# A change to a kernel

A Trainium2 kernel in raw Bass. Each change is traced through the code before it is run; then its result is given, and at the end why.

## The inputs

From the reference program:

~~~python
kernel_name = 'mk_vit_tower_d1_tok_img512_r4_c966cf'
~~~

The reference program's inputs, by name, type and shape:

~~~text
x: float32 [64, 3, 224, 224]
L0_tok_W: float32 [128, 2352]
L0_tok_b: float32 [128]
L0_tok_class_token: float32 [1, 128]
L0_tok_pos_embed: float32 [65, 128]
L0_attn_Wq: float32 [128, 128]
L0_attn_bq: float32 [128]
L0_attn_Wk: float32 [128, 128]
L0_attn_bk: float32 [128]
L0_attn_Wv: float32 [128, 128]
L0_attn_bv: float32 [128]
L0_attn_Wo: float32 [128, 128]
L0_attn_bo: float32 [128]
L0_ffn_ln_scale: float32 [128]
L0_ffn_ln_bias: float32 [128]
L0_ffn_shared_in_w: float32 [512, 128]
L0_ffn_shared_out_w: float32 [128, 256]
L0_ffn_shared_out_b: float32 [128]
L0_ffn_expert_in_w: float32 [512, 128]
L0_ffn_expert_out_weight: float32 [8, 128, 256]
L0_ffn_expert_out_bias: float32 [8, 128]
L0_ffn_group_gate_w: float32 [2, 128]
L0_ffn_expert_gate_w: float32 [8, 128]
L0_ffn_group_bias: float32 [2]
L0_ffn_expert_bias: float32 [8]
~~~

## The kernel

This version passes the check below. Parts that the changes do not touch are left out, as marked.

~~~python
from contextlib import ExitStack
import numpy as np
import concourse.bass as bass
from concourse import mybir
F32 = mybir.dt.float32
ALU = mybir.AluOpType
ACT = mybir.ActivationFunctionType
AX = mybir.AxisListType
IMAGES, CHANNELS, SIDE, GRID = 64, 3, 224, 8
PATCH = SIDE // GRID
NPATCH = GRID * GRID
SEQ = NPATCH + 1
D = 128
IN_D = CHANNELS * PATCH * PATCH
NMAIN = IN_D // 128
NTAIL = IN_D - NMAIN * 128
GROUP_IMAGES = 8
GROUPS = IMAGES // GROUP_IMAGES
TOK = GROUP_IMAGES * NPATCH
TILES = TOK // 128
HEADS, DH = 8, 16
HP = HEADS // 2
H = 256
HC = H // 128
EXPERTS, EG = 8, 4
NGATE = 2 + EXPERTS
# ... lines 27 to 48 left out
        self.sem = ctx.enter_context(nc.semaphore(name))
        self.per = per
def need(engine, event, g, k=None):
    value = event.per * g + (event.per if k is None else k)
    if isinstance(value, int) and value <= 0:
        return
    engine.wait_ge(event.sem, value)
def vit_tower(nc, A, out):
    ctx = ExitStack()
    with ctx:
# ... lines 59 to 82 left out
        w_in = sb("w_in", [128, 2, 2 * H])
        w_gate = sb("w_gate", [128, NGATE])
        gate_b = sb("gate_b", [128, NGATE])
# ... lines 86 to 116 left out
        probs_t = [sb(f"probs_t{i}", [128, 512]) for i in range(2)]
# ... lines 118 to 123 left out
        h2 = [sb(f"h2_{i}", [128, TOK]) for i in range(2)]
# ... lines 125 to 129 left out
        z_t = sb("z_t", [128, TOK])
        cls_scores = sb("cls_scores", [128, IMAGES // 2 * HEADS])
        g_logit = sb("g_logit", [128, TILES, 2])
        e_logit = sb("e_logit", [128, TILES * 2, EG])
# ... lines 134 to 147 left out
        silu = [sb(f"silu{i}", [128, TOK]) for i in range(2)]
        hidden = [sb(f"hidden{i}", [128, HC, TOK]) for i in range(2)]
# ... lines 150 to 193 left out
        scores = ps("scores", [128, 2, 512])
        B0 = ps("B0", [128, 512])
        B1 = ps("B1", [128, 512])
        O = ps("O", [128, 512])
        C0 = ps("C0", [128, 512])
        C1 = ps("C1", [128, 512])
# ... lines 200 to 211 left out
        qt_full, q_done = ev("qt_full"), ev("q_done", 2)
        v_full, v_done = ev("v_full"), ev("v_done", 2)
        s_full, max_done, sub_done = ev("s_full", TILES), ev("max_done", TILES), ev("sub_done", TILES)
        exp_done, psum_done = ev("exp_done", 2 * TILES), ev("psum_done", TILES)
        sum_done, rec_done = ev("sum_done", 2), ev("rec_done", 2)
        pt_full, pt_done, pv_full = ev("pt_full", TILES), ev("pt_done", TILES), ev("pv_full", TILES)
# ... lines 218 to 223 left out
        z_done, zt_full, zt_done = ev("z_done", TILES), ev("zt_full"), ev("zt_done")
        g_full, shift_done, rexp_done = ev("g_full"), ev("shift_done"), ev("rexp_done")
        route_step, comb_done, count_done = ev("route_step", 17), ev("comb_done"), ev("count_done")
        cnt_full, cnt_done = ev("cnt_full"), ev("cnt_done")
        ina_full, inb_full = ev("ina_full", 4), ev("inb_full", 4)
        silu_done, hid_done = ev("silu_done", 4), ev("hid_done", 4)
        sh_full, ysh_done = ev("sh_full"), ev("ysh_done")
        e_full, prod_done = ev("e_full", 2 * TILES), ev("prod_done", 2 * TILES)
# ... lines 232 to 240 left out
        rest_loads = [(wq[:, :], A["wq"]), (wk[:, :], A["wk"]), (wv[:, :], A["wv"]), (wo[:, :], A["wo"]),
                      (bk_col[:, :], A["bk_col"]), (bv_col[:, :], A["bv_col"]),
                      (bq_row[:, :], A["bq_row"].to_broadcast([128, D])),
                      (bk_row[:, :], A["bk_row"].to_broadcast([128, D])),
                      (bo_row[:, :], A["bo_row"].to_broadcast([128, D])),
                      (cls_row[:, :], A["cls_row"].to_broadcast([128, D])),
                      (pos0_row[:, :], A["pos0_row"].to_broadcast([128, D])),
                      (ln_scale[:, :], A["ln_scale"]), (ln_bias[:, :], A["ln_bias"]),
                      (w_in[:, :, :], A["w_in"]), (w_gate[:, 0:2], A["w_gate_g"]), (w_gate[:, 2:NGATE], A["w_gate_e"]),
                      (gate_b[:, 0:2], A["gate_b_g"].to_broadcast([128, 2])),
                      (gate_b[:, 2:NGATE], A["gate_b_e"].to_broadcast([128, EXPERTS])),
# ... lines 252 to 254 left out
        def groups(engine, body):
            body(0, 0)
            body(1, 1)
            with engine.Fori(2, GROUPS - 3, 2) as g:
                body(g, 0)
                body(g + 1, 1)
            body(GROUPS - 2, 0)
            body(GROUPS - 1, 1)
        def has_next(g):
            return not (isinstance(g, int) and g == GROUPS - 1)
        def has_last(g):
            return not (isinstance(g, int) and g == 0)
# ... lines 267 to 272 stand in the diff
            def load_x(g):
                for i, (a, b) in enumerate(PIECES):
                    need(sp, x_used, g - 1, i + 1)
                    src = A["x_main"][bass.ds(g, 1), :, a:b, :].rearrange("g p j t -> (g p) j t")
                    sp.dma_start(x_main[:, a:b, :], src).then_inc(x_in[i].sem, 16)
# ... lines 278 to 285 left out
            for dst, src in first_loads[:1]:
                sp.dma_start(dst, src).then_inc(w_first.sem, 16)
            load_x(0)
            for dst, src in rest_loads[14:]:
                sp.dma_start(dst, src).then_inc(w_rest.sem, 16)
            def body(g, par):
                if has_next(g):
                    load_x(g + 1)
                if has_last(g):
                    store(g - 1)
            groups(sp, body)
            store(GROUPS - 1)
            need(sp, yout_done, GROUPS)
            sp.dma_start(out[:, 0, :], y_out[0:IMAGES, 0:D]).then_inc(stored.sem, 16)
            sp.wait_ge(stored.sem, 32 * GROUPS + 16)
        @block.tensor
        def _(pe):
            mm = nc.tensor.matmul
# ... lines 304 to 322 left out
            def to_natural(g):
                need(pe, hT_done, g)
                need(pe, h2_done, g - 1)
                transposes(B0, [h_t[:, t * 128:(t + 1) * 128] for t in range(TILES)]).then_inc(nat_full.sem, 1)
            def normed_t(g):
                need(pe, hn_done, g)
                need(pe, zt_done, g - 1)
                transposes(B1, [hn_nat[:, t * 128:(t + 1) * 128] for t in range(TILES)]).then_inc(hnt_full.sem, 1)
            def k_proj(g):
                need(pe, hnt_done, g)
                mm(B1[:, :], wk[:, :], hn_t[:, :], start=True, stop=True).then_inc(k_full.sem, 1)
            def q_proj(g):
                for t in range(TILES):
                    last = mm(B0[:, t * D:(t + 1) * D], hn_t[:, t * 128:(t + 1) * 128], wq[:, :], start=True, stop=True)
                last.then_inc(q_full.sem, 1)
            def k_sums(g):
                need(pe, kt_done, g)
                need(pe, o1_done, g - 1)
                for t in range(TILES):
                    last = mm(O[:, t * 16:(t + 1) * 16], k_t[:, t * 128:(t + 1) * 128], k_sel[:, :], start=True, stop=True)
                last.then_inc(ks_full.sem, 1)
            def v_proj(g):
                need(pe, qraw_done, g)
                for t in range(TILES):
                    last = mm(B0[:, t * D:(t + 1) * D], hn_t[:, t * 128:(t + 1) * 128], wv[:, :], start=True, stop=True)
                last.then_inc(v_full.sem, 1)
            def q_transpose(g):
                need(pe, qn_done, g)
                need(pe, kbd_done, g)
                transposes(B1, [q_nat[:, t * 128:(t + 1) * 128] for t in range(TILES)]).then_inc(qt_full.sem, 1)
# ... lines 353 to 359 stand in the diff
                    b = 2 * p + b2
                    last = mm(scores[:, b2, 0:HP * SEQ], q_mask[:, b, :, :].rearrange("p e n -> p (e n)"),
                              k_bd[:, b, :, :].rearrange("p h m -> p (h m)"), start=True, stop=True)
# ... lines 363 to 377 stand in the diff
                if p == 0:
                    need(pe, v_done, g)
                    need(pe, cscore_done, g)
                elif p == 2:
                    need(pe, o1_done, g, 2)
                for hp in range(HP):
                    c = (p % 2) * 256 + hp * 64
                    pair = v_bd[:, bass.ds(g * TILES + p, 1), hp, :, :].rearrange("p a b c -> p (a b c)")
                    last = mm(O[:, c:c + 64], probs_t[p % 2][:, hp * 128:(hp + 1) * 128], pair, start=True, stop=True)
# ... lines 387 to 392 stand in the diff
                need(pe, ot_done, g)
                need(pe, pt_done, g)
                for t in range(TILES):
                    last = mm(B0[:, t * D:(t + 1) * D], attn_t[:, t * 128:(t + 1) * 128], wo[:, :],
                              start=True, stop=True)
                last.then_inc(y_full.sem, 1)
            def z_transpose(g):
                need(pe, z_done, g)
                transposes(B1, [z_nat[:, t * 128:(t + 1) * 128] for t in range(TILES)]).then_inc(zt_full.sem, 1)
            def gates(g, tiles, rows):
                need(pe, zt_done, g)
                need(pe, prod_done, g - 1)
                for t in range(tiles):
                    last = mm(C0[0:rows, t * NGATE:(t + 1) * NGATE], z_t[:, t * 128:t * 128 + rows], w_gate[:, :],
                              start=True, stop=True)
# ... lines 408 to 423 stand in the diff
                last.then_inc(cnt_full.sem, 1)
            def shared_out(g, t, rows, final):
                if t == 0:
                    need(pe, hid_done, g)
                    need(pe, cnt_done, g)
                cols = slice(t * 128, t * 128 + rows)
                dst = C0[0:rows, t * D:(t + 1) * D]
                for c in range(HC):
                    mm(dst, hidden[0][:, c, cols], w_sout[:, c, :], start=(c == 0), stop=False)
                last = mm(dst, count_t[:, cols], out_bias[:, :], start=False, stop=True)
                if final:
                    last.then_inc(sh_full.sem, 1)
            def expert(g, u, rows):
                t, half = u // 2, u % 2
                if u == 1:
                    need(pe, ysh_done, g)
                elif u >= 2:
                    need(pe, prod_done, g, u - 1)
                dst = (C1, C0)[half]
                for c in range(HC):
                    last = mm(dst[0:rows, :], hidden[1][:, c, t * 128:t * 128 + rows],
                              w_eout[:, c, half * EG:(half + 1) * EG, :].rearrange("p e d -> p (e d)"),
                              start=(c == 0), stop=(c == HC - 1))
                last.then_inc(e_full.sem, 1)
            pe.wait_ge(w_first.sem, FIRST)
            patch(0, 0, NMAIN + 1)
            pe.wait_ge(w_rest.sem, REST)
            pe.wait_ge(hcls_step.sem, 4)
            nc.tensor.transpose(B1[:, 0:128], hn_cls[:, :], ident).then_inc(cpe.sem, 1)
            pe.wait_ge(cact.sem, 1)
            mm(O[:, 0:128], hn_cls_t[:, :], wq[:, :], start=True, stop=True)
            mm(O[:, 128:256], hn_cls_t[:, :], wk[:, :], start=True, stop=True)
            mm(O[:, 256:384], hn_cls_t[:, :], wv[:, :], start=True, stop=True)
            mm(O[:, 384:512], bv_col[:, 0:1].to_broadcast([128, 128]), wo[:, :], start=True, stop=True)\
# ... lines 458 to 460 left out
            nc.tensor.transpose(C0[:, 0:128], k_cls[:, :], ident)
            nc.tensor.transpose(C0[:, 128:256], qn_cls[:, :], ident).then_inc(cpe.sem, 1)
            normed_t(0)
            def body(g, par):
                nxt, last = has_next(g), has_last(g)
# ... lines 466 to 475 stand in the diff
                    ffn_in(g - 1, 0, TOK)
                    ffn_in(g - 1, 1, TOK)
                q_transpose(g)
# ... lines 479 to 533 stand in the diff
            gates(L, TILES, 128)
            need(pe, cscore_done, L)
            for half in range(2):
                last = nc.tensor.transpose(O[:, half * 128:(half + 1) * 128],
                                           cls_scores[:, half * 128:(half + 1) * 128], ident)
            last.then_inc(tpe.sem, 1)
            ffn_in(L, 0, TOK)
            ffn_in(L, 1, TOK)
            ffn_in(L, 2, TOK)
            ffn_in(L, 3, TOK)
            pe.wait_ge(tdve.sem, 11)
            for half in range(2):
                last = nc.tensor.transpose(B0[:, half * 128:(half + 1) * 128],
                                           tc_prob[:, 2 * half:2 * half + 2, :].rearrange("p b m -> p (b m)"), ident)
            last.then_inc(tpe.sem, 1)
            counts(L, TILES, 128)
            for t in range(TILES):
                shared_out(L, t, 128, t == TILES - 1)
            for u in range(6):
                expert(L, u, 128)
            pe.wait_ge(tdve.sem, 14)
            pe.wait_ge(tpool.sem, 1)
            mm(O[:, 0:IMAGES], v_cls_rows[:, :], tc_pcc_bd[:, :, :, :].rearrange("p a b c -> p (a b c)"),
               start=True, stop=False, skip_group_check=True)
            for pair in range(IMAGES // 2):
                last = mm(O[:, 2 * pair:2 * pair + 2], tc_pv[:, pair, :], const[:, C_B2:C_B2 + 2],
# ... lines 560 to 563 left out
            mm(B0[0:IMAGES, 0:D], tc_attn_t[:, :], wo[:, :], start=True, stop=True).then_inc(tpe.sem, 1)
# ... lines 565 to 576 left out
        def _(act):
            def go(dst, src, func=ACT.Copy, **kw):
                return nc.scalar.activation(dst, src, func, **kw)
            def natural(g, par):
                need(act, nat_full, g)
                need(act, hbo_done, g - 2)
                go(h_nat[par][:, :], B0[:, :]).then_inc(nat_done.sem, 1)
            def normed_t(g):
                need(act, hnt_full, g)
                go(hn_t[:, :], B1[:, :]).then_inc(hnt_done.sem, 1)
            def k_plain(g):
                need(act, k_full, g)
                go(k_t[:, :], B1[:, :], ACT.Relu, bias=bk_col[:, 0:1]).then_inc(kt_done.sem, 1)
            def q_masked(g):
                need(act, qt_full, g)
                for e in range(2):
                    go(q_mask[:, :, e, :], B1[:, :].rearrange("p (b n) -> p b n", n=NPATCH),
                       scale=const[:, C_PAR + e:C_PAR + e + 1]).then_inc(q_done.sem, 1)
            def v_blocks(g):
                need(act, v_full, g)
                for b2 in range(2):
                    r = slice(64 * b2, 64 * b2 + 64)
                    go(v_bd[r, bass.ds(g * TILES, TILES), :, b2, :], B0[r, :].rearrange("p (a h c) -> p a h c", h=HP, c=32))\
                        .then_inc(v_done.sem, 1)
            def k_blocks(g):
                need(act, k_full, g)
                for hp in range(HP):
                    r = slice(32 * hp, 32 * hp + 32)
                    go(k_bd[r, :, hp, 0:NPATCH], B1[r, :].rearrange("p (b m) -> p b m", m=NPATCH), ACT.Relu,
                       bias=bk_col[r, 0:1])\
                        .then_inc(kbd_done.sem, 1)
            def exps(g, p):
                need(act, sub_done, g, p + 1)
# ... lines 610 to 612 left out
                go(probs[p % 2][:, :, :].rearrange("p h (b m) -> p h b m", b=2),
                   shift[p % 2][:, :, :, 0:NPATCH].rearrange("p b h m -> p h b m"), ACT.Exp).then_inc(exp_done.sem, 1)
                go(exp_cls[:, p], shift[p % 2][:, :, :, NPATCH].rearrange("p b h -> p h b"), ACT.Exp)\
                    .then_inc(exp_done.sem, 1)
            def probs_out(g, p):
# ... lines 618 to 624 stand in the diff
            def z_out(g, n):
                need(act, zt_full, g)
                need(act, inb_full, g - 1)
                go(z_t[:, 0:n], B1[:, 0:n], ACT.Identity, scale=ln_scale[:, 0:1], bias=ln_bias[:, 0:1])\
                    .then_inc(zt_done.sem, 1)
            def route_exp(g, tiles, rows):
                need(act, shift_done, g)
                go(e_exp[0:rows, 0:2 * tiles, :], e_shift[0:rows, 0:2 * tiles, :], ACT.Exp).then_inc(rexp_done.sem, 1)
# ... lines 633 to 639 stand in the diff
            for dst, src in first_loads[1:]:
                act.dma_start(dst, src).then_inc(w_first.sem, 16)
            for dst, src in rest_loads[:14]:
                act.dma_start(dst, src).then_inc(w_rest.sem, 16)
            act.wait_ge(cpe.sem, 1)
            go(hn_cls_t[:, :], B1[:, 0:128]).then_inc(cact.sem, 1)
            natural(0, 0)
            act.wait_ge(cpe.sem, 3)
            go(k_cls_t[:, :], C0[:, 0:1]).then_inc(cact.sem, 1)
            go(qn_cls_t[:, :], C0[:, 128:129]).then_inc(cact.sem, 1)
            act.wait_ge(pool_init.sem, POOL_INIT)
            act.wait_ge(cact.sem, 3)
            for hp in range(HP):
                r = slice(32 * hp, 32 * hp + 32)
                go(k_bd[r, :, hp, NPATCH:SEQ], k_cls_t[r, 0:1].unsqueeze(2).to_broadcast([32, GROUP_IMAGES, 1]))\
                    .then_inc(cact.sem, 1)
            normed_t(0)
            def body(g, par):
# ... lines 658 to 665 stand in the diff
                    silus(g - 1, 1, TOK)
                q_masked(g)
                if last:
# ... lines 669 to 687 stand in the diff
            route_exp(L, TILES, 128)
            act.wait_ge(tdve.sem, 4)
            go(tc_exp[:, :, :], tc_shift[:, :, :], ACT.Exp).then_inc(tact.sem, 1)
            go(tc_cc_exp[:, :], tc_cc[:, :], ACT.Exp).then_inc(tact.sem, 1)
            for k in range(4):
                silus(L, k, TOK)
            act.wait_ge(tpe.sem, 2)
            go(tc_prob_t[:, :], B0[:, 0:256]).then_inc(tact.sem, 1)
            counts_out(L, TOK)
            act.wait_ge(tpe.sem, 3)
            go(tc_attn_t[:, :], O[:, 0:IMAGES]).then_inc(tact.sem, 1)
            z_out(GROUPS, IMAGES)
            route_exp(GROUPS, 1, IMAGES)
            for k in range(4):
                silus(GROUPS, k, IMAGES)
            counts_out(GROUPS, IMAGES)
        @block.vector
        def _(dve):
            v = nc.vector
            def bcast(ap, n):
                return ap.unsqueeze(len(ap.shape)).to_broadcast(list(ap.shape) + [n])
            def moments(src, stats, m, var, scale, offset, bn_done, step, var_done, g, tiles, rows):
                r, T = slice(0, rows), slice(0, tiles)
                for t in range(tiles):
                    v.bn_stats(stats[r, t, :], src[r, t * 128:(t + 1) * 128]).then_inc(bn_done.sem, 1)
                need(dve, bn_done, g, tiles)
                v.tensor_tensor(m[r, 1, T], stats[r, T, 1], stats[r, T, 4], ALU.add).then_inc(step.sem, 1)
                v.tensor_tensor(m[r, 2, T], stats[r, T, 1], stats[r, T, 4], ALU.subtract).then_inc(step.sem, 1)
                v.tensor_tensor(m[r, 3, T], stats[r, T, 2], stats[r, T, 5], ALU.add).then_inc(step.sem, 1)
                need(dve, step, g, 2)
                v.tensor_scalar(m[r, 0, T], m[r, 1, T], 0.5, None, ALU.mult).then_inc(step.sem, 1)
# ... lines 719 to 721 left out
                v.tensor_tensor(m[r, 5, T], m[r, 3, T], m[r, 4, T], ALU.add).then_inc(step.sem, 1)
                need(dve, step, g, 6)
                v.tensor_scalar(var[r, T], m[r, 5, T], scale / D, offset, ALU.mult, ALU.add).then_inc(var_done.sem, 1)
# ... lines 725 to 729 left out
            def tokens(g):
                need(dve, acc_full, g)
                v.scalar_tensor_tensor(h_t[:, :].rearrange("p (b n) -> p b n", n=NPATCH),
                                       acc[:, :].rearrange("p (b n) -> p b n", n=NPATCH), tok_b[:, 0:1],
                                       pos_t[:, :].unsqueeze(1).to_broadcast([128, GROUP_IMAGES, NPATCH]),
                                       ALU.add, ALU.mult).then_inc(hT_done.sem, 1)
# ... lines 736 to 746 left out
            def q_norm(g):
                need(dve, ks_full, g)
                sums = O[:, 0:TILES * 16].rearrange("p (t n) -> p t n", n=16)
                v.tensor_scalar(q_sum_eps[:, :, :], sums[:, :, 0:HEADS], ATTN_EPS, None, ALU.add).then_inc(ks_step.sem, 1)
# ... lines 751 to 760 left out
            def row_maxes(g, p):
# ... lines 762 to 766 left out
                v.tensor_tensor(shift[p % 2][:, :, :, :], s, bcast(row_max[p % 2][:, :, :], SEQ), ALU.subtract)\
                    .then_inc(sub_done.sem, 1)
            def row_sums(g, p):
                need(dve, exp_done, g, 2 * p + 2)
                v.tensor_reduce(patch_sum[:, p], probs[p % 2][:, :, :].rearrange("p h (b m) -> p h b m", b=2), AX.X,
                                ALU.add).then_inc(psum_done.sem, 1)
# ... lines 773 to 782 left out
            def attn_scale(g, half):
                need(dve, pv_full, g, 2 * half + 2)
                need(dve, rec_done, g, half + 1)
                o = O[:, :].rearrange("p (a b e d) -> p a b e d", a=8, b=2, e=2)
                for e in range(2):
                    r = slice(64 * e, 64 * e + 64)
                    rec = row_rec[r, 2 * half:2 * half + 2].rearrange("p a h b -> p (a h) b")
                    v.tensor_tensor(attn_patch[half][r], o[r, :, :, e, :], bcast(rec, DH), ALU.mult)\
                        .then_inc(o1_done.sem, 1)
            def attn_sum(g, half):
# ... lines 793 to 797 left out
                dst = attn_nat[:, 2 * half:2 * half + 2].rearrange("p a h e d -> p (a h) e d")
                for b2 in range(2):
                    for e in range(2):
                        o, r = slice(64 * b2, 64 * b2 + 64), slice(64 * e, 64 * e + 64)
                        v.tensor_tensor(dst[o, :, e, :], attn_patch[half][r, :, b2, :], cls[r, :, b2, :], ALU.add)\
                            .then_inc(attn_done.sem, 1)
            def residual(g, par):
                need(dve, y_full, g)
                need(dve, hbo_done, g)
                v.tensor_tensor(h2[par][:, :], B0[:, :], h_bo[:, :], ALU.add).then_inc(h2_done.sem, 1)
            def norm2(g, src, tiles, rows):
                need(dve, h2_done, g)
                moments(src, stats2, mv2, var2, 1.0 + LN_EPS, LN_EPS * LN_EPS, bn2_done, mv2_step, var2_done, g, tiles,
# ... lines 811 to 831 stand in the diff
                need(dve, rexp_done, g - 1)
                v.tensor_tensor(e_shift[r, 0:S], e_logit[r, 0:S], bcast(e_max[r, 0:S], EG), ALU.subtract)\
                    .then_inc(shift_done.sem, 1)
                lj = e_logit[r, 0:S].unsqueeze(2).to_broadcast([rows, S, EG, EG])
                ge = e_ge[r, 0:S].rearrange("p s (i j) -> p s i j", j=EG)
                chained(v.tensor_tensor(ge, lj, bcast(e_logit[r, 0:S], EG), ALU.is_ge))
                chained(v.tensor_tensor(e_ge[r, 0:S], e_ge[r, 0:S],
                                        const[r, C_TRI:C_TRI + 16].unsqueeze(1).to_broadcast([rows, S, 16]), ALU.mult))
                chained(v.tensor_reduce(e_row[r, 0:S], ge, AX.X, ALU.add))
                chained(v.tensor_reduce(e_col[r, 0:S], ge.rearrange("p s i j -> p s j i"), AX.X, ALU.add))
                chained(v.tensor_tensor(e_top[r, 0:S], e_row[r, 0:S], e_col[r, 0:S], ALU.subtract))
                chained(v.tensor_tensor(e_row[r, 0:S], e_top[r, 0:S],
                                        const[r, C_THR:C_THR + EG].unsqueeze(1).to_broadcast([rows, S, EG]), ALU.is_lt))
                cnt = count[r, 0:T, 0:EXPERTS].rearrange("p t (a e) -> p t a e", e=EG)
# ... lines 846 to 851 stand in the diff
                chained(v.tensor_tensor(e_keep[r, 0:T], ex, count[r, 0:T, 0:EXPERTS], ALU.mult))
                chained(v.tensor_tensor(e_group[r, 0:T].rearrange("p t (a e) -> p t a e", e=EG),
                                        e_exp[r, 0:S].rearrange("p (t a) e -> p t a e", a=2), bcast(g_sel[r, 0:T], EG),
                                        ALU.mult))
                chained(v.tensor_reduce(e_den[r, 0, 0:T], e_keep[r, 0:T], AX.X, ALU.add))
                chained(v.tensor_reduce(e_den[r, 1, 0:T], e_group[r, 0:T], AX.X, ALU.add))
                chained(v.scalar_tensor_tensor(e_den[r, 2, 0:T], e_den[r, 1, 0:T], 1e-8, e_den[r, 0, 0:T],
                                               ALU.mult, ALU.add))
                chained(v.reciprocal(e_den[r, 3, 0:T], e_den[r, 2, 0:T]))
                v.tensor_tensor(comb[r, 0:T], e_keep[r, 0:T], bcast(e_den[r, 3, 0:T], EXPERTS), ALU.mult)\
                    .then_inc(comb_done.sem, 1)
                assert n == route_step.per, n
            def hidden_mul(g, k, n):
# ... lines 865 to 871 stand in the diff
                v.tensor_tensor(y_shared[0:rows, 0:tiles * D], C0[0:rows, 0:tiles * D], src[0:rows, 0:tiles * D], ALU.add)\
                    .then_inc(ysh_done.sem, 1)
            def weigh(g, u, rows):
                t, half = u // 2, u % 2
                need(dve, e_full, g, u + 1)
                if u == 0:
                    need(dve, comb_done, g)
                if half == 0:
                    if t >= 2:
                        need(dve, tree1_done, g, t - 1)
                    else:
                        need(dve, tree1_done, g - 1)
                src = (C1, C0)[half]
                v.tensor_tensor(prod[t % 2][0:rows, half, :].rearrange("p (e d) -> p e d", d=D),
                                src[0:rows, :].rearrange("p (e d) -> p e d", d=D),
                                bcast(comb[0:rows, t, half * EG:(half + 1) * EG], D), ALU.mult).then_inc(prod_done.sem, 1)
            def output(g, tiles, rows):
                need(dve, ysh_done, g)
                need(dve, tree_done, g, tiles)
                need(dve, stored, g - 1)
                v.tensor_tensor(y_out[0:rows, 0:tiles * D], y_shared[0:rows, 0:tiles * D],
                                routed[0:rows, 0:tiles].rearrange("p t d -> p (t d)"), ALU.add).then_inc(yout_done.sem, 1)
            dve.wait_ge(w_first.sem, FIRST)
            dve.wait_ge(w_rest.sem, REST)
            v.tensor_tensor(h_cls[:, :], cls_row[:, :], pos0_row[:, :], ALU.mult).then_inc(hcls_step.sem, 1)
# ... lines 897 to 907 left out
            v.tensor_tensor(q_cls_raw[:, :], O[:, 0:128], bq_row[:, :], ALU.add).then_inc(cdve.sem, 1)
            v.tensor_tensor(k_cls_raw[:, :], O[:, 128:256], bk_row[:, :], ALU.add).then_inc(cdve.sem, 1)
# ... lines 910 to 914 left out
            v.tensor_reduce(k_cls_sum[:, 0:8], kv, AX.X, ALU.add).then_inc(cdve.sem, 1)
            dve.wait_ge(cdve.sem, 6)
            v.tensor_scalar(k_cls_sum[:, 8:16], k_cls_sum[:, 0:8], ATTN_EPS, None, ALU.add).then_inc(cdve.sem, 1)
# ... lines 918 to 920 left out
            v.tensor_tensor(qn_cls[:, :].rearrange("p (h d) -> p h d", d=DH),
                            q_cls[:, :].rearrange("p (h d) -> p h d", d=DH), bcast(k_cls_sum[:, 16:24], DH),
                            ALU.mult).then_inc(cdve.sem, 1)
            v.tensor_copy(v_cls[:, :], O[:, 256:384]).then_inc(cdve.sem, 1)
            v.tensor_tensor(bo2[:, :], O[:, 384:512], bo_row[:, :], ALU.add).then_inc(cdve.sem, 1)
            dve.wait_ge(cdve.sem, 11)
            for e in range(2):
                r = slice(64 * e, 64 * e + 64)
                v.tensor_copy(v_cls_hp[r], v_cls[r].rearrange("p (h e d) -> p h e d", e=2, d=DH)[:, :, e, :])\
                    .then_inc(cdve.sem, 1)
            v.tensor_tensor(cc_mul[:, :], qn_cls[:, :], k_cls[:, :], ALU.mult).then_inc(cdve.sem, 1)
            v.tensor_tensor(v_cls_rows[:, :], v_cls[:, :], const[:, C_HMASK:C_HMASK + 128], ALU.mult)\
                .then_inc(cdve.sem, 1)
            v.tensor_tensor(h_cls_bo[:, :], h_cls[:, :], bo2[:, :], ALU.add).then_inc(cdve.sem, 1)
            dve.wait_ge(cdve.sem, 16)
            v.tensor_reduce(cc_row[:, :], cc_mul[:, :].rearrange("p (h d) -> p h d", d=DH), AX.X, ALU.add)\
                .then_inc(cdve.sem, 1)
            dve.wait_ge(cdve.sem, 17)
            v.tensor_tensor(cc_pick[:, :], cc_row[:, :], const[:, C_HROW:C_HROW + 8], ALU.mult).then_inc(cdve.sem, 1)
            dve.wait_ge(cdve.sem, 18)
            dve.wait_ge(cact.sem, 3)
            v.tensor_scalar(k_sel[:, HEADS:16], const[:, C_HEAD:C_HEAD + HEADS], qn_cls_t[:, 0:1], None, ALU.mult)\
                .then_inc(cdve.sem, 1)
            v.tensor_reduce(cc_col[:, :], cc_pick[:, :], AX.X, ALU.add).then_inc(cdve.sem, 1)
            norm1(0, 0)
# ... lines 946 to 954 stand in the diff
                    hidden_mul(g - 1, 2, TOK)
                    hidden_mul(g - 1, 3, TOK)
# ... lines 957 to 974 stand in the diff
                residual(g, par)
                norm2(g, h2[par], TILES, 128)
                if nxt:
                    tokens(g + 1)
# ... lines 979 to 994 stand in the diff
            dve.wait_ge(tdve.sem, 1)
            v.tensor_scalar(tc_max[:, :], tc_max0[:, :], cc_col[:, 0:1], None, ALU.max).then_inc(tdve.sem, 1)
            dve.wait_ge(tdve.sem, 2)
            v.tensor_tensor(tc_shift[:, :, :], s, bcast(tc_max[:, :], NPATCH), ALU.subtract).then_inc(tdve.sem, 1)
            v.tensor_scalar(tc_cc[:, :], tc_max[:, :], -1.0, cc_col[:, 0:1], ALU.mult, ALU.add).then_inc(tdve.sem, 1)
            hidden_mul(L, 0, TOK)
            dve.wait_ge(tact.sem, 2)
            v.tensor_reduce(tc_sum[:, 0, :], tc_exp[:, :, :], AX.X, ALU.add).then_inc(tdve.sem, 1)
            dve.wait_ge(tdve.sem, 5)
            v.tensor_tensor(tc_sum[:, 1, :], tc_sum[:, 0, :], tc_cc_exp[:, :], ALU.add).then_inc(tdve.sem, 1)
# ... lines 1005 to 1007 left out
            v.tensor_tensor(tc_pcc[:, :], tc_cc_exp[:, :], tc_sum[:, 2, :], ALU.mult).then_inc(tdve.sem, 1)
            dve.wait_ge(tdve.sem, 8)
            for half in range(2):
                v.tensor_tensor(tc_pcc_bd[:, half],
                                tc_pcc[:, 2 * half:2 * half + 2].unsqueeze(1).to_broadcast([128, 16, 2]),
                                bcast(const[:, C_PMASK:C_PMASK + 16], 2), ALU.mult).then_inc(tdve.sem, 1)
            v.tensor_tensor(tc_prob[:, :, :], tc_exp[:, :, :], bcast(tc_sum[:, 2, :], NPATCH), ALU.mult)\
                .then_inc(tdve.sem, 1)
            hidden_mul(L, 1, TOK)
            hidden_mul(L, 2, TOK)
            hidden_mul(L, 3, TOK)
            dve.wait_ge(tact.sem, 3)
            v.tensor_tensor(tc_pv[0:64, :, :].rearrange("p a (h d) -> p (a h) d", d=DH)[:, 0:128].rearrange("p (a e) d -> p a e d", e=2),
                            v_bd[0:64, 0:16, :, 0, :].rearrange("p a h (e d) -> p (a h) e d", e=2),
                            bcast(tc_prob_t[0:64, 0:128].rearrange("p (a e) -> p a e", e=2), DH), ALU.mult)\
                .then_inc(tdve.sem, 1)
            shared_add(L, h2[1], TILES, 128)
            weigh(L, 0, 128)
            weigh(L, 1, 128)
            v.tensor_tensor(tc_pv[0:64, :, :].rearrange("p a (h d) -> p (a h) d", d=DH)[:, 128:256].rearrange("p (a e) d -> p a e d", e=2),
                            v_bd[0:64, 16:32, :, 0, :].rearrange("p a h (e d) -> p (a h) e d", e=2),
                            bcast(tc_prob_t[0:64, 128:256].rearrange("p (a e) -> p a e", e=2), DH), ALU.mult)\
                .then_inc(tdve.sem, 1)
            v.tensor_copy(tc_sum[:, 0, :], tc_sum[:, 2, :]).then_inc(tdve.sem, 1)
            for u in range(2, 7):
                weigh(L, u, 128)
            dve.wait_ge(tpe.sem, 4)
            v.tensor_tensor(h2[0][0:IMAGES, 0:D], B0[0:IMAGES, 0:D], h_cls_bo[0:IMAGES, :], ALU.add)\
                .then_inc(h2_done.sem, 1)
# ... lines 1037 to 1043 stand in the diff
            weigh(GROUPS, 0, IMAGES)
            weigh(GROUPS, 1, IMAGES)
            output(GROUPS, 1, IMAGES)
        @block.gpsimd
        def _(pool):
# ... lines 1049 to 1052 left out
            def norm_scale2(g, tiles, rows):
                need(pool, var2_done, g)
                q.tensor_tensor(rstd2[0:rows, 0:tiles], var2[0:rows, 0:tiles], neg_half[0:rows, 0:tiles], ALU.pow)\
                    .then_inc(rstd2_done.sem, 1)
            def bias_residual(g, par):
# ... lines 1058 to 1060 left out
                q.tensor_tensor(h_bo[:, :].rearrange("p (t d) -> p t d", d=D),
                                h_nat[par][:, :].rearrange("p (t d) -> p t d", d=D),
                                bo2[:, :].unsqueeze(1).to_broadcast([128, TILES, D]), ALU.add).then_inc(hbo_done.sem, 1)
            def class_value(g, half):
                need(pool, rec_done, g, half + 1)
                need(pool, attn_done, g - 1, 4 * half + 4)
                pair = slice(2 * half, 2 * half + 2)
                q.tensor_tensor(p_cls[half][:, :, :, :], exp_cls[:, pair],
                                row_rec[:, pair], ALU.mult).then_inc(pcls_done.sem, 1)
# ... lines 1070 to 1075 left out
            def expert_sum(g, t, rows):
# ... lines 1077 to 1080 left out
                q.tensor_tensor(tree[i][r, :], prod[i][r, 0, :], prod[i][r, 1, :], ALU.add).then_inc(tree1_done.sem, 1)
# ... lines 1082 to 1095 left out
            q.tensor_scalar(cls_var[:, :], cls_mv[:, 1:2], LN_EPS, None, ALU.add).then_inc(cpow_step.sem, 1)
# ... lines 1097 to 1100 left out
            def body(g, par):
                nxt, last = has_next(g), has_last(g)
# ... lines 1103 to 1116 left out
            L = GROUPS - 1
            pool.wait_ge(tact.sem, 3)
            q.tensor_tensor(tc_pv[64:128, :, :].rearrange("p a (h e d) -> p (a h) e d", e=2, d=DH),
                            v_bd[64:128, :, :, 1, :].rearrange("p a h (e d) -> p (a h) e d", e=2),
                            tc_prob_t[64:128, :].rearrange("p (a e) -> p a e", e=2).unsqueeze(3)
                            .to_broadcast([64, 128, 2, DH]), ALU.mult).then_inc(tpool.sem, 1)
# ... lines 1123 to 1177 left out
~~~

## The check

Each version is built for the chip and then run in the instruction-level simulator with its race detector on. The run must end, and the outputs must be finite and agree with the reference within bounds. A version can fail by a data race, a semaphore race, a deadlock, NaN or inf, wrong values, a read of memory that it has not written, or a refusal by the build. The simulator fills memory that was never written with NaN and refuses most reads of bytes that still belong to an earlier tile.

## Change 1, to the kernel above

~~~diff
--- before.py
+++ after.py
@@ -267,6 +267,10 @@
         def out_rows(g, b2):
             rows = out.rearrange("(g t b) n d -> g b n t d", t=TILES, b=2)
             return rows[bass.ds(g, 1), b2, 1:SEQ, :, :].rearrange("g n t d -> (g n) t d")
+        def prob_bank(p):
+            return (B0, B1, B0, B0)[p]
+        def ffn_banks(k):
+            return (C0, C1) if k % 2 == 0 else (scores[:, 0, :], scores[:, 1, :])
         block = ctx.enter_context(nc.Block())
         @block.sync
         def _(sp):
@@ -353,7 +357,8 @@
             def score(g, p):
                 if p == 0:
                     need(pe, q_done, g)
-                    need(pe, sub_done, g - 1)
+                    if has_last(g):
+                        need(pe, hid_done, g - 1)
                 else:
                     need(pe, sub_done, g, p)
                 for b2 in range(2):
@@ -363,15 +368,13 @@
                 last.then_inc(s_full.sem, 1)
             def prob_transpose(g, p):
                 need(pe, exp_done, g, 2 * p + 2)
-                dst = (B0, B0, B1, B0)[p]
+                dst = prob_bank(p)
                 if p == 0:
                     need(pe, v_done, g)
                 elif p == 1:
-                    need(pe, pt_done, g, 1)
-                elif p == 2 and has_last(g):
-                    need(pe, cnt_done, g - 1)
-                elif p == 3:
-                    need(pe, pt_done, g, 2)
+                    need(pe, q_done, g)
+                else:
+                    need(pe, pt_done, g, (1, 3)[p - 2])
                 transposes(dst, [probs[p % 2][:, hp, :] for hp in range(HP)]).then_inc(pt_full.sem, 1)
             def prob_v(g, p):
                 need(pe, pt_done, g, p + 1)
@@ -387,6 +390,9 @@
                 last.then_inc(pv_full.sem, 1)
             def attn_transpose(g):
                 need(pe, attn_done, g)
+                need(pe, pt_done, g, 2)
+                if has_last(g):
+                    need(pe, cnt_done, g - 1)
                 transposes(B1, [attn_nat[:, t].rearrange("p h e d -> p (h e d)") for t in range(TILES)])\
                     .then_inc(ot_full.sem, 1)
             def out_proj(g):
@@ -408,16 +414,24 @@
                 last.then_inc(g_full.sem, 1)
             def ffn_in(g, k, n):
                 net, c = k // 2, k % 2
+                a_bank, b_bank = ffn_banks(k)
                 if k == 0:
                     need(pe, route_step, g, 2)
+                    need(pe, prod_done, g - 1)
+                elif k == 1:
+                    need(pe, sub_done, g)
                 else:
-                    need(pe, hid_done, g, k)
-                mm(C0[:, 0:n], w_in[:, net, c * 128:(c + 1) * 128], z_t[:, 0:n], start=True, stop=True)\
+                    need(pe, hid_done, g, k - 1)
+                mm(a_bank[:, 0:n], w_in[:, net, c * 128:(c + 1) * 128], z_t[:, 0:n], start=True, stop=True)\
                     .then_inc(ina_full.sem, 1)
-                mm(C1[:, 0:n], w_in[:, net, H + c * 128:H + (c + 1) * 128], z_t[:, 0:n], start=True, stop=True)\
+                mm(b_bank[:, 0:n], w_in[:, net, H + c * 128:H + (c + 1) * 128], z_t[:, 0:n], start=True, stop=True)\
                     .then_inc(inb_full.sem, 1)
             def counts(g, tiles, rows):
                 need(pe, count_done, g)
+                if isinstance(g, int) and g >= GROUPS - 1:
+                    need(pe, zt_done, g)
+                else:
+                    need(pe, pt_done, g + 1, 2)
                 for t in range(tiles):
                     last = nc.tensor.transpose(B1[0:EXPERTS + 1, t * 128:t * 128 + rows], count[0:rows, t, :],
                                                ident[0:rows, 0:rows])
@@ -466,10 +480,10 @@
                 def fill(j0, j1):
                     if nxt:
                         patch(g + 1, j0, j1)
-                if last:
-                    gates(g - 1, TILES, 128)
                 k_proj(g)
                 q_proj(g)
+                if last:
+                    gates(g - 1, TILES, 128)
                 k_sums(g)
                 v_proj(g)
                 if last:
@@ -479,55 +493,57 @@
                 if last:
                     ffn_in(g - 1, 2, TOK)
                     ffn_in(g - 1, 3, TOK)
+                fill(0, 1)
                 score(g, 0)
-                fill(0, 2)
+                fill(1, 3)
                 score(g, 1)
-                if last:
-                    counts(g - 1, TILES, 128)
-                fill(2, 3)
+                fill(3, 4)
                 prob_transpose(g, 0)
-                if last:
-                    shared_out(g - 1, 0, 128, False)
+                fill(4, 5)
                 prob_v(g, 0)
                 score(g, 2)
-                fill(3, 5)
+                fill(5, 7)
                 prob_transpose(g, 1)
-                if last:
-                    shared_out(g - 1, 1, 128, False)
+                fill(7, 8)
                 prob_v(g, 1)
                 score(g, 3)
-                fill(5, 7)
+                fill(8, 10)
                 prob_transpose(g, 2)
                 if last:
+                    counts(g - 1, TILES, 128)
+                fill(10, 11)
+                prob_v(g, 2)
+                fill(11, 12)
+                prob_transpose(g, 3)
+                if last:
+                    shared_out(g - 1, 0, 128, False)
+                    shared_out(g - 1, 1, 128, False)
+                prob_v(g, 3)
+                if last:
                     shared_out(g - 1, 2, 128, False)
-                prob_v(g, 2)
-                fill(7, 9)
-                prob_transpose(g, 3)
-                if last:
                     shared_out(g - 1, 3, 128, True)
-                prob_v(g, 3)
-                fill(9, 12)
-                if last:
                     expert(g - 1, 0, 128)
                     expert(g - 1, 1, 128)
+                fill(12, 14)
                 attn_transpose(g)
-                fill(12, 15)
                 if last:
                     expert(g - 1, 2, 128)
                 out_proj(g)
-                fill(15, NMAIN + 1)
+                fill(14, NMAIN + 1)
                 if last:
                     expert(g - 1, 3, 128)
-                    expert(g - 1, 4, 128)
-                    expert(g - 1, 5, 128)
-                z_transpose(g)
                 if nxt:
                     to_natural(g + 1)
                 if last:
+                    expert(g - 1, 4, 128)
+                z_transpose(g)
+                if last:
+                    expert(g - 1, 5, 128)
                     expert(g - 1, 6, 128)
-                    expert(g - 1, 7, 128)
                 if nxt:
                     normed_t(g + 1)
+                if last:
+                    expert(g - 1, 7, 128)
             pe.wait_ge(cdve.sem, 19)
             groups(pe, body)
             L = GROUPS - 1
@@ -618,7 +634,7 @@
                 need(act, pt_full, g, p + 1)
                 if p >= 2:
                     need(act, pv_full, g, p - 1)
-                go(probs_t[p % 2][:, :], (B0, B0, B1, B0)[p][:, :]).then_inc(pt_done.sem, 1)
+                go(probs_t[p % 2][:, :], prob_bank(p)[:, :]).then_inc(pt_done.sem, 1)
             def attn_out(g):
                 need(act, ot_full, g)
                 go(attn_t[:, :], B1[:, :]).then_inc(ot_done.sem, 1)
@@ -633,7 +649,7 @@
             def silus(g, k, n):
                 need(act, ina_full, g, k + 1)
                 need(act, hid_done, g if k >= 2 else g - 1, k - 1 if k >= 2 else None)
-                go(silu[k % 2][:, 0:n], C0[:, 0:n], ACT.Silu).then_inc(silu_done.sem, 1)
+                go(silu[k % 2][:, 0:n], ffn_banks(k)[0][:, 0:n], ACT.Silu).then_inc(silu_done.sem, 1)
             def counts_out(g, n):
                 need(act, cnt_full, g)
                 go(count_t[:, 0:n], B1[0:EXPERTS + 1, 0:n]).then_inc(cnt_done.sem, 1)
@@ -658,8 +674,6 @@
                 nxt, last = has_next(g), has_last(g)
                 k_plain(g)
                 k_blocks(g)
-                if last:
-                    route_exp(g - 1, TILES, 128)
                 v_blocks(g)
                 if last:
                     silus(g - 1, 0, TOK)
@@ -669,19 +683,22 @@
                     silus(g - 1, 2, TOK)
                     silus(g - 1, 3, TOK)
                 exps(g, 0)
-                if last:
-                    counts_out(g - 1, TOK)
                 exps(g, 1)
+                if last:
+                    route_exp(g - 1, TILES, 128)
                 probs_out(g, 0)
                 exps(g, 2)
                 probs_out(g, 1)
                 exps(g, 3)
                 probs_out(g, 2)
+                if last:
+                    counts_out(g - 1, TOK)
                 probs_out(g, 3)
                 attn_out(g)
+                if nxt:
+                    natural(g + 1, 1 - par)
                 z_out(g, TOK)
                 if nxt:
-                    natural(g + 1, 1 - par)
                     normed_t(g + 1)
             groups(act, body)
             L = GROUPS - 1
@@ -811,21 +828,23 @@
                         rows)
                 need(dve, rstd2_done, g)
                 normalise(z_nat, src, mv2, rstd2, z_done, tiles, rows)
-            def route(g, tiles, rows):
+            def logits(g, tiles, rows):
+                r, T, S = slice(0, rows), tiles, 2 * tiles
+                gates_ps = C0[r, 0:T * NGATE].rearrange("p (t n) -> p t n", n=NGATE)
+                gb = gate_b[r, :].unsqueeze(1).to_broadcast([rows, T, NGATE])
+                need(dve, g_full, g)
+                v.tensor_tensor(g_logit[r, 0:T], gates_ps[:, :, 0:2], gb[:, :, 0:2], ALU.add).then_inc(route_step.sem, 1)
+                v.tensor_tensor(e_logit[r, 0:S].rearrange("p (t a) e -> p t (a e)", a=2), gates_ps[:, :, 2:NGATE],
+                                gb[:, :, 2:NGATE], ALU.add).then_inc(route_step.sem, 1)
+            def choose(g, tiles, rows):
                 def chained(ins):
                     nonlocal n
                     ins.then_inc(route_step.sem, 1)
                     n += 1
                     need(dve, route_step, g, n)
-                n = 0
+                n = 2
                 r, T, S = slice(0, rows), tiles, 2 * tiles
-                gates_ps = C0[r, 0:T * NGATE].rearrange("p (t n) -> p t n", n=NGATE)
-                gb = gate_b[r, :].unsqueeze(1).to_broadcast([rows, T, NGATE])
-                need(dve, g_full, g)
-                v.tensor_tensor(g_logit[r, 0:T], gates_ps[:, :, 0:2], gb[:, :, 0:2], ALU.add).then_inc(route_step.sem, 1)
-                n += 1
-                chained(v.tensor_tensor(e_logit[r, 0:S].rearrange("p (t a) e -> p t (a e)", a=2), gates_ps[:, :, 2:NGATE],
-                                        gb[:, :, 2:NGATE], ALU.add))
+                need(dve, route_step, g, n)
                 chained(v.tensor_tensor(g_sel[r, 0:T, 1], g_logit[r, 0:T, 1], g_logit[r, 0:T, 0], ALU.is_gt))
                 chained(v.tensor_scalar(g_sel[r, 0:T, 0], g_sel[r, 0:T, 1], -1.0, 1.0, ALU.mult, ALU.add))
                 chained(v.tensor_reduce(e_max[r, 0:S], e_logit[r, 0:S], AX.X, ALU.max))
@@ -846,6 +865,14 @@
                 need(dve, cnt_full, g - 1)
                 v.tensor_tensor(cnt, e_row[r, 0:S].rearrange("p (t a) e -> p t a e", a=2), bcast(g_sel[r, 0:T], EG),
                                 ALU.mult).then_inc(count_done.sem, 1)
+            def weights(g, tiles, rows):
+                def chained(ins):
+                    nonlocal n
+                    ins.then_inc(route_step.sem, 1)
+                    n += 1
+                    need(dve, route_step, g, n)
+                n = 11
+                r, T, S = slice(0, rows), tiles, 2 * tiles
                 need(dve, count_done, g)
                 need(dve, rexp_done, g)
                 ex = e_exp[r, 0:S].rearrange("p (t a) e -> p t (a e)", a=2)
@@ -865,7 +892,7 @@
                 net, c = k // 2, k % 2
                 need(dve, silu_done, g, k + 1)
                 need(dve, inb_full, g, k + 1)
-                v.tensor_tensor(hidden[net][:, c, 0:n], silu[k % 2][:, 0:n], C1[:, 0:n], ALU.mult)\
+                v.tensor_tensor(hidden[net][:, c, 0:n], silu[k % 2][:, 0:n], ffn_banks(k)[1][:, 0:n], ALU.mult)\
                     .then_inc(hid_done.sem, 1)
             def shared_add(g, src, tiles, rows):
                 need(dve, sh_full, g)
@@ -946,9 +973,9 @@
             def body(g, par):
                 nxt, last = has_next(g), has_last(g)
                 q_add(g)
+                if last:
+                    logits(g - 1, TILES, 128)
                 q_norm(g)
-                if last:
-                    route(g - 1, TILES, 128)
                 if last:
                     hidden_mul(g - 1, 0, TOK)
                     hidden_mul(g - 1, 1, TOK)
@@ -957,18 +984,21 @@
                 row_maxes(g, 0)
                 row_maxes(g, 1)
                 row_sums(g, 0)
+                if last:
+                    choose(g - 1, TILES, 128)
                 row_maxes(g, 2)
                 row_sums(g, 1)
+                attn_scale(g, 0)
                 row_maxes(g, 3)
-                attn_scale(g, 0)
+                if last:
+                    weights(g - 1, TILES, 128)
                 row_sums(g, 2)
                 attn_sum(g, 0)
                 row_sums(g, 3)
-                if last:
-                    shared_add(g - 1, h2[1 - par], TILES, 128)
                 attn_scale(g, 1)
                 attn_sum(g, 1)
                 if last:
+                    shared_add(g - 1, h2[1 - par], TILES, 128)
                     weigh(g - 1, 0, 128)
                     weigh(g - 1, 1, 128)
                     weigh(g - 1, 2, 128)
@@ -979,16 +1009,18 @@
                 if last:
                     weigh(g - 1, 3, 128)
                     weigh(g - 1, 4, 128)
-                    weigh(g - 1, 5, 128)
                 if nxt:
                     norm1(g + 1, 1 - par)
                 if last:
+                    weigh(g - 1, 5, 128)
                     weigh(g - 1, 6, 128)
                     weigh(g - 1, 7, 128)
                     output(g - 1, TILES, 128)
             groups(dve, body)
             L = GROUPS - 1
-            route(L, TILES, 128)
+            logits(L, TILES, 128)
+            choose(L, TILES, 128)
+            weights(L, TILES, 128)
             dve.wait_ge(tpe.sem, 1)
             s = O[:, 0:256].rearrange("p (a m) -> p a m", m=NPATCH)
             v.tensor_reduce(tc_max0[:, :], s, AX.X, ALU.max).then_inc(tdve.sem, 1)
@@ -1037,7 +1069,9 @@
             norm2(GROUPS, h2[0], 1, IMAGES)
             weigh(L, 7, 128)
             output(L, TILES, 128)
-            route(GROUPS, 1, IMAGES)
+            logits(GROUPS, 1, IMAGES)
+            choose(GROUPS, 1, IMAGES)
+            weights(GROUPS, 1, IMAGES)
             for k in range(4):
                 hidden_mul(GROUPS, k, IMAGES)
             shared_add(GROUPS, h2[0], 1, IMAGES)
~~~

### Trace

1. Hunks, in order.
- Helpers `prob_bank` (B0, B1, B0, B0) and `ffn_banks` (even k: C0/C1; odd k: the two `scores` banks).
- `score`: the p == 0 wait becomes `hid_done` of g-1.
- `prob_transpose`: new banks and waits on `q_done` and `pt_done`.
- `attn_transpose`: new waits on `pt_done` and `cnt_done` before B1.
- `ffn_in`: new banks; waits on `prod_done`, `sub_done`, `hid_done`. `counts`: new wait before B1.
- PE body: gates, counts, fills, shared_out, experts and `z_transpose` move.
- ACT: `probs_out` and `silus` follow the new banks; `route_exp`, `counts_out` and `natural` move.
- DVE: `route` splits into `logits`, `choose`, `weights`; `hidden_mul` takes its bank; body and tails reorder.

2. B banks. Could a probability transpose land on live data? p=0 writes B0 after `need(pe, v_done, g)`, so `v_blocks` has read it. p=1 writes B1 after `need(pe, q_done, g)`, whose two increments are the B1 reads in `q_masked`. p=2 takes B0 after pt_done 4g+1, and p=3 after 4g+3. `counts(g-1)` takes B1 after `need(pe, pt_done, g + 1, 2)`, which for its argument g-1 is 4g+2. `attn_transpose` waits on the same copy and on cnt_done. These accesses are ordered.

3. FFN banks inside the loop. Take group 1, which runs `ffn_in(0, k)`. k=0 writes C0/C1 after route_step 2, so both gate reads are finished. k=1 writes the two score banks after sub_done >= 4*0+4 = 4, which group 0's four `row_maxes` supply. k=2 waits hid_done 1, so C0 and C1 of k=0 are consumed. k=3 waits hid_done 2, which does the same for the score banks. `score(1,0)` waits hid_done 4; the multiply waits on silu_done, so the ACT read of bank 0 is covered too. No overlap of `scores` with the FFN remains.

4. The routing split. `logits` makes route_step 1 and 2, and `choose` begins with `n = 2` and waits for it. Its chained operations are three up to `e_max` (5), then ge, mask, two reduces, subtract and is_lt (11). `weights` starts at `n = 11`; six chained operations give 17. `ev("route_step", 17)` and the assertion agree. `e_shift` still waits for the previous rexp_done, and `cnt` for the previous cnt_full. The split keeps its order.

5. Does the new interleaving block inside the loop? ACT puts `route_exp(g-1)` after `exps(g,1)`. DVE reaches `choose` after `row_sums(g,0)`, which needs only `exps(g,0)`. Then `row_maxes(g,2)` needs score 2, behind `prob_v(g,0)`, behind `probs_out(g,0)`, which follows route_exp; the chain runs forward. `attn_scale(g,0)` before `row_maxes(g,3)` needs pv_full 2, from `prob_v(g,1)`, which PE issues before `score(g,3)`. `rec_done` producers are left out.

ACT's `counts_out` before `probs_out(g,3)` matches PE's counts before `prob_transpose(g,3)`. At the end of the body, expert 5 waits prod_done 5 per `u - 1` = 4, and weigh 3 and 4 precede norm1. Expert 6 waits for weigh 5, which follows norm1(g+1); that needs `natural(g+1)`, now ahead of `z_out` on ACT, and PE has issued `to_natural(g+1)`. No cycle appears in the printed lines. Fills run 0 to NMAIN+1 without a gap (0,1,3,4,5,7,8,10,11,12,14,19).

6. C0 and B1 in the second half of the body. `shared_out(g-1, 0)` writes C0 after all hid_done, hence after the silu of k=2. Expert 1 waits ysh_done before C0. `out_proj` waits all pt_done and ot_done before B0. `z_transpose` writes B1 after out_proj on PE, which already waited for the `attn_out` read. `normed_t(g+1)` waits zt_done g. These hold.

7. Tail for L = 7. `ffn_in(7,1)` waits sub_done 4*7+4 = 32. Increments: `row_maxes` has one `.then_inc(sub_done.sem, 1)`, called four times in each of eight bodies: 32. It passes. `counts(7)` takes the `g >= GROUPS - 1` branch and waits zt_done 8, supplied by `z_out(7)`.

8. Tail for the class rows, g = GROUPS = 8. ACT calls `silus(GROUPS, k, IMAGES)` for k = 0..3; each waits ina_full 4*8+k+1, so 33 to 36. Groups 0 to 7 give 32 of these through `ffn_in`, the only printed producer, so the class rows need `ffn_in` with g = 8. The PE lines that would call it (565 to 576) are left out and untouched by the diff.

What would that call wait for? k=0: route_step 8*17+2, from `logits(GROUPS, ...)`, and prod_done 8*7+8 = 64, from `weigh(L, 7)`. Both come. k=1: `need(pe, sub_done, g)` gives 4*8+4 = 36. `need` returns early only for values <= 0, so the wait is emitted.

9. Can sub_done reach 36? `row_maxes` is called only in the DVE body, whose calls are printed for p = 0 to 3. The tail softmax subtracts with `.then_inc(tdve.sem, 1)` and leaves sub_done alone. There is no group 8 of scores. The total stays at 32. The old branch waited on `hid_done` for every k > 0 and had no such bound; `counts` received a special case for the last groups and this wait received none.

10. Follow it. PE stops before the k=1 matmul, so ina_full stays at 33. ACT stops in `silus(8, 1)` at 34, DVE in `hidden_mul(8, 1)` waiting silu_done 34, and the final output and its store never come. If the omitted lines made no such call, ACT's wait for ina_full 34 would still have no printed producer. Both readings end in a stall, independent of timing.

11. Weighing. The bank hand-overs and the loop order close on printed waits, so no race is found ahead of the tail. The wait for sub_done 36 against 32 increments is certain on every schedule. Forecast: groups 0 to 7 run, then PE hangs in the class-row FFN.

Verdict before the run: it deadlocks (chance of passing: 3 in 100).

### Result

The version deadlocked.

~~~text
DeadlockException: Deadlock detected!
simulate(): machine quiescent with 31 timeline(s) still parked — deadlock:
  The program has branches, so an instruction said to be still to come may never run.
  Core 0: PE is stuck at I-1859 (Matmult, kernel.py:425): sub_done (Sem137) is 32 and must be >= 36. Everything found on this core that adds to it has run; DVE I-3716 (TensorTensor, kernel.py:784) is the last in program order.
  Core 0: PL is stuck at I-4361 (TensorTensor, kernel.py:1115): prod_done (Sem176) is 64 and must be >= 66. DVE I-3987 (TensorTensor, kernel.py:912) would ad
~~~

## Trying a fix

Steps 8 and 9 found it: PE waits in `ffn_in(8, 1)` for sub_done 36, while `row_maxes` stops at 32. The PL wait, cut in the message, is downstream: DVE's `weigh` would supply prod_done 66. The class rows need `hid_done` 32, freeing the score banks group 7 used.

~~~diff
--- before.py
+++ after.py
@@ -419,4 +419,6 @@
                     need(pe, route_step, g, 2)
                     need(pe, prod_done, g - 1)
+                elif k == 1 and isinstance(g, int) and g >= GROUPS:
+                    need(pe, hid_done, g - 1)
                 elif k == 1:
                     need(pe, sub_done, g)
~~~

Group 8 has no scores, so the last users of the score banks are the silu and multiply of group 7's k = 3. The wait for `hid_done` 32 covers both, and group 7 supplies all 32 increments. Groups 0 to 7 keep their wait. `counts` for group 8 waits for zt_done 9, which `z_out(GROUPS)` supplies. The remaining risk is a race or a tail ordering fault that the stall hid, partly in left-out lines. Chance of passing: 85 in 100.

The patched version passed the check.

The pass confirms that group 8's wait for scores that never come was the fault, and that nothing it hid fails the check in the simulator; the patched version was not run on a chip. The patch cures the fault: it waits for the real last use of the score banks. Groups 0 to 7 keep their wait and the new bank plan, so no part of the change is given up. No other printed wait on `sub_done` is reached for a group without scores. The try is wrong that group 7 supplies all 32 `hid_done` increments: groups 0 to 7 supply four each, and group 7 the last four.

## Why change 1 failed

The deciding rule is in `need`: it waits for `event.per * g` plus `event.per` or `k`, and returns early only for values of zero or less, so a group without scores still emits the wait.

The earlier kernel waited `need(pe, hid_done, g, k)`, which for this call is 33, and `hidden_mul(GROUPS, 0, IMAGES)` supplies it.

A chip would hang too (not run): the Trainium skill's page on debugging hangs lists unsatisfiable semaphore waits among the causes.

The trace in hindsight. The forecast was right, and steps 8 and 9 decided it; their figures recount.

Step 1 is wrong that the DVE tails reorder: each `route` call there becomes its three parts, called in the old order. Step 5 has two false counts. "expert 5 waits prod_done 5" is wrong: `u - 1` = 4, so the target is 4 within the group, met by weigh 3. "Expert 6 waits for weigh 5" is wrong: its target is 5, met by weigh 4; it is expert 7, with target 6, that needs weigh 5. Neither touches the finding, and no cycle follows.

Step 8 rested on left-out PE lines for the class-row call; the parked Matmult now supports it. Step 5 left the `rec_done` producers open; the patched version's pass settles that doubt for the simulator only.

To carry over. When a wait in a helper is moved to another semaphore, evaluate it at every argument the helper receives, tail calls included, and count whether the new semaphore's producers reach the target that the argument gives.
